# A change to a kernel

A Trainium2 kernel in raw Bass for eight cores. Each change is traced through the code before it is run; then its result is given, and at the end why.

## The inputs

The reference program's inputs, by name, type and shape, before any split over the cores:

~~~text
L0_attn_x: float32 [8, 2048, 1024]
L0_attn_W_kv: float32 [1024, 256]
L0_attn_g_kv: float32 [256]
L0_attn_W_kdec: float32 [256, 1024]
L0_attn_W_vdec: float32 [256, 1024]
L0_attn_W_q: float32 [1024, 512]
L0_attn_W_qdec: float32 [512, 1024]
L0_attn_W_krope: float32 [1024, 512]
L0_attn_W_qrope: float32 [512, 512]
L0_attn_W_o: float32 [1024, 1024]
L0_ffn_wqkv: float32 [2, 1024, 1536]
L0_ffn_q_scale: float32 [2, 64]
L0_ffn_k_scale: float32 [2, 64]
L0_ffn_wo: float32 [2, 512, 1024]
L0_ffn_ln_g: float32 [2, 1024]
L0_ffn_ln_b: float32 [2, 1024]
L0_ffn_w1: float32 [2, 1024, 5460]
L0_ffn_b1: float32 [2, 5460]
L0_ffn_w2: float32 [2, 2730, 1024]
L0_ffn_b2: float32 [2, 1024]
~~~

## The kernel

This version passes the check below. Parts that the changes do not touch are left out, as marked.

~~~python
import itertools
import numpy as np
import ml_dtypes
import concourse.bass as bass
import concourse.mybir as mybir
from concourse.bass_utils import run_bass_kernel_spmd
F32 = mybir.dt.float32
BF16 = mybir.dt.bfloat16
AF = mybir.ActivationFunctionType
ALU = mybir.AluOpType
AX = mybir.AxisListType
T = 2048
D = 1024
NCH = 8
MLA_SCALE = 1.0 / float(np.sqrt(96.0))
HID = 2730
NHC = 22
GA_ROW = 64
WINDOW = 512
QK_SCALE = 8.0
NEG = -1.0e30
SLACK = 60.0
def _host_constants():
# ... lines 24 to 46 left out
    c["c_rope"] = np.stack([np.tile(np.cos(fr), (8, 1)),
                            np.concatenate([np.tile(-np.sin(fr), (4, 1)), np.tile(np.sin(fr), (4, 1))])]
# ... lines 49 to 63 left out
def vap(h, col_off, dims):
    a = h if isinstance(h, bass.AP) else h.ap()
    return bass.AP(a.tensor, a.offset + col_off, [list(a.ap[0])] + [list(d) for d in dims])
def build_program():
    nc = bass.Bass("TRN2", target_bir_lowering=False)
    sems = {}
    def S(name):
        if name not in sems:
            sems[name] = nc.alloc_semaphore(name=name)
        return sems[name]
    xT_in = nc.dram_tensor("xT", [D, T], F32, kind="ExternalInput").ap()
    out_t = nc.dram_tensor("out", [D, T], F32, kind="ExternalOutput").ap()
# ... lines 76 to 83 left out
    W = {k: nc.dram_tensor(k, v, F32, kind="ExternalInput").ap() for k, v in wshapes.items()}
    C = {}
    for k, arr in _host_constants().items():
        dt = BF16 if arr.dtype == ml_dtypes.bfloat16 else F32
        C[k] = nc.dram_tensor(k, list(arr.shape), dt, kind="ExternalInput").ap()
    kc_hbm = nc.dram_tensor("kc_scratch", [8, 128, T], BF16, kind="Internal").ap()
    qx_hbm = nc.dram_tensor("qx_scratch", [8, 128, T], BF16, kind="Internal").ap()
    kr_hbm = nc.dram_tensor("kr_scratch", [4, 128, T], BF16, kind="Internal").ap()
    qr_hbm = nc.dram_tensor("qr_scratch", [4, 128, T], BF16, kind="Internal").ap()
    v_hbm = nc.dram_tensor("v_scratch", [16, 128, 1024], BF16, kind="Internal").ap()
    at_hbm = nc.dram_tensor("at_scratch", [D, T], BF16, kind="Internal").ap()
    P1 = nc.alloc_psum_tensor("P1", [128, 2048], F32)
    P2 = nc.alloc_psum_tensor("P2", [128, 1024], F32)
    P3 = nc.alloc_psum_tensor("P3", [128, 1024], F32)
    def bank(q):
        if q < 4:
            return P1[:, q * 512:(q + 1) * 512]
        if q < 6:
            return P2[:, (q - 4) * 512:(q - 3) * 512]
        return P3[:, (q - 6) * 512:(q - 5) * 512]
    def region(off, size, names):
        out, end = [], off + size
        for nm, shape, dt in names:
            out.append(nc.alloc_sbuf_tensor_at(nm, list(shape), dt, offset=off))
            off += int(np.prod(shape[1:])) * mybir.dt.size(dt)
        assert off <= end, (names[0][0], off, end)
        return out
    CO_AT = (nc.sbuf_base + 63) & ~63
    id_bf, mask2, bones, sel, onesf, pcol, bnd, tri = region(CO_AT, 2688, [
        ("id_bf", [128, 128], BF16), ("mask2", [128, 256], BF16), ("bones", [128, 64], BF16),
        ("sel", [128, 128], BF16), ("onesf", [128, 128], F32), ("pcol", [128, 152], F32),
        ("bnd", [128, 24], F32), ("tri", [128, 128], BF16)])
    Y_AT = CO_AT + 2688
    XB_AT = Y_AT + 65600
# ... lines 118 to 120 left out
    QW_AT = R3_AT + 16384
    WO_AT = QW_AT + 24576
# ... lines 123 to 161 left out
    (QW,) = region(QW_AT, 24576, [("QW", [128, 8 * 1536], BF16)])
    (WO,) = region(WO_AT, 8192, [("WO", [128, 4 * 1024], BF16)])
# ... lines 164 to 183 left out
    def xbsh(c, lo, n):
        o = c * (T + 1) + lo + (0 if c >= 4 else 1)
        return XB[:, o:o + n]
    def xbc(c, lo, n):
        o = c * (T + 1) + lo + 1
        return XB[:, o:o + n]
    fplan = []
    fwait = []
    def fput(ev):
        fplan.append(ev)
        for it in fwait:
            it[0] -= 1
        while fwait and min(fwait)[0] <= 0:
            it = min(fwait)
            fwait.remove(it)
            fplan.append(it[2])
    def flater(units, ev):
        fwait.append([units, len(fplan) + 0.01 * len(fwait), ev])
    def f_stats(b):
        fplan.append(("lsum0", b))
        fplan.append(("lst0", b))
    def f_first(b, norm):
        for i, ev in enumerate((("kv", b, 0), ("kv", b, 1), ("qc", b, 0), ("qc", b, 1), ("qc", b, 2),
                                ("kvs", b), ("qc", b, 3))):
            fput(ev)
            if norm is not None and i in (2, 6):
                fplan.append(("lap0", norm, i // 4))
        for m in range(4):
            fput(("kr", b, m))
            flater(2, ("rad", "kr", b, m))
            if norm is not None and m % 2:
                fplan.append(("lap0", norm, 2 + m // 2))
        flater(3, ("nb", 0, b))
    def f_second(b, norm):
        for m in range(4):
            fput(("qr", b, m))
            flater(2, ("rad", "qr", b, m))
            if norm is not None:
                fplan.append(("lap0", norm, m))
        flater(3, ("nb", 1, b))
# ... lines 224 to 237 left out
    def f_content(ty, ms):
        for m in ms:
            for b in range(4):
                fput((("kc", "qx")[ty], m, b))
            flater(6, ("nb", 2 + ty, m))
    def f_v(g):
        for tt in range(16):
            fput(("v", g, tt))
# ... lines 246 to 253 left out
    while fwait:
        it = min(fwait)
        fwait.remove(it)
        fplan.append(it[2])
# ... lines 258 to 262 left out
    for ev in fplan:
# ... lines 264 to 272 left out
        elif k in ("kr", "qr"):
            r = rope_no[ev] = len(rope_no)
            done = [("rt_v", r + 1)]
        elif k in ("kc", "qx"):
# ... lines 277 to 287 left out
    FU = len(sems_of)
    nb_use = [fuse[ev] for ev in fplan if ev[0] == "nb"]
    def nb_pieces(ev):
        ty, i = ev[1], ev[2]
        if ty < 2:
            return [(("kr", "qr")[ty], i, m) for m in range(4)]
        return [(("kc", "qx")[ty - 2], i, b) for b in range(4)]
    group_of = {}
    for ev in fplan:
        if ev[0] == "nb":
            for j, pc_ in enumerate(nb_pieces(ev)):
                group_of[pc_] = (nb_no[ev], j)
    def nb_col(ev):
        ty, i = ev[1], ev[2]
        return (0, 4, 8, 16)[ty] + i
    ph_heads = {(0, 0): (0, 1, 2, 3, 4), (0, 1): (5, 6), (1, 0): (7, 8, 9, 10), (1, 1): (11, 12, 13, 14, 15)}
    ph_slots = {(0, 0): 80, (0, 1): 44, (1, 0): 80, (1, 1): 80}
    mitems = []
    for ph in ((0, 0), (0, 1), (1, 0), (1, 1)):
        for h in ph_heads[ph]:
            for qb in range(4):
                for kp in range(2 * qb + 2):
                    mitems.append((h, qb, kp))
    m_last = {}
    for i, (h, qb, kp) in enumerate(mitems):
        m_last[4 * h + qb] = i
    def m_tiles(i):
        h, qb, kp = mitems[i]
        out = []
        for q in range(2):
            kt = 2 * kp + q
            q0 = max(0, 128 * (kt - 4 * qb))
            out.append((kt, q0, 512 - q0, 512 if q else q0, kt >= 4 * qb))
        return out
# ... lines 322 to 326 left out
    NIT = len(items)
# ... lines 328 to 330 left out
    def item_parts(n):
        w, p, j = items[n]
        if w == 0:
            return ([(0, 0, 512, 0)], [(1, 128, 384, 128), (3, 384, 128, 0)], [(2, 256, 256, 256)])[j]
        if j == 0:
            return [(4 * w - 1, 0, 512, 0)]
        if j == 1:
            return [(4 * w, 0, 512, 0)]
        q = j - 2
        return [(4 * w - 4 + q, 0, 128 * (q + 1), 0),
                (4 * w + q + 1, 128 * (q + 1), 384 - 128 * q, 128 * (q + 1))]
    def item_mask(n):
        w, p, j = items[n]
        if w == 0:
            return ((0, 128, 1), (0, 128, 2), (256, 128, 1))[j]
        if j == 0:
            return (384, 0, 1)
        if j == 1:
            return (0, 128, 1)
        return (128 * (j - 2), 0, 2)
    def item_cols(n):
        return (256, 512) if items[n][0] == 0 and items[n][2] == 2 else (0, 512)
# ... lines 353 to 355 left out
    def put(ev, dt):
        clock[0] += dt
        plan.append(ev)
        drop()
    def drop():
        while late and min(late)[0] <= clock[0]:
            it = min(late)
            late.remove(it)
            clock[0] += it[3]
            plan.append(it[2])
    def later(after, ev, dt):
        late.append((clock[0] + after, len(plan) + 0.001 * len(late), ev, dt))
    def qk_units(b, t):
        for c in range(4):
            put(("qk", b, t, c), 1.75)
            if c == 3:
                later(3.5, ("nrm", b, t), 0.3)
                base = 7.0 if t == 0 else 13.0
                later(base, ("rope", b, t), 0.0)
                for cc in range(4):
                    later(base + 7.0 + 0.9 * cc, ("bc", b, t, cc), 0.25)
            yield None
    def v_units(b):
        for i in range(4):
            put(("v", b, i), 1.75)
            if b == 3 and i == 3:
                ln_units(0, 0.5)
            yield None
# ... lines 384 to 386 left out
    def ln_units(b, after):
        for nm, i, dt in ln_steps:
            later(after + dt, (nm, b) if i is None else (nm, b, i), 2.2 if nm == "lst" else 0.0)
    def wo_units(b):
        for m in range(8):
            put(("wo", b, m), 0.9)
            yield None
        if b == 1:
            ready = [it[0] for it in late if it[2] == ("lax", 0, 3)]
            ln_units(1, max([1.0] + [r - clock[0] + 0.1 for r in ready]))
# ... lines 397 to 402 left out
    def flush(w):
        for it in sorted(late):
            if it[2][0] in ("nrm", "rope", "bc") and it[2][1] <= w:
                late.remove(it)
                plan.append(it[2])
# ... lines 408 to 450 left out
    def ln_list(b):
        return [(nm, b) if i is None else (nm, b, i) for nm, i, dt in ln_steps]
    ln2, ln3 = ln_list(2), ln_list(3)
    s2_ln = {0: ln2[0:3], 1: ln2[3:5], 2: ln2[5:7], 4: ln2[7:8], 5: ln2[8:10], 6: ln2[10:12], 7: ln2[12:14],
             8: ln2[14:16], 9: ln3[0:3], 10: ln3[3:5], 11: ln3[5:7], 13: ln3[7:8], 14: ln3[8:10],
             15: ln3[10:12], 16: ln3[12:14], 17: ln3[14:16], 18: [("mld", None)]}
    w2_parts = (0, 4, 8, 13, 17, 22)
    mi = 0
    s2_plan = {}
    for ly in range(2):
        out = s2_plan[ly] = []
        lo_head = ph_heads[(ly, 0)][0]
        hi_head = ph_heads[(ly, 1)][-1]
        for hh in range(2):
            for hc in range(NHC):
                for blk in range(2):
                    if hh == 0:
                        for ev in s2_ln.get(2 * hc + blk, ()):
                            if ev[0] == "mld":
                                out += [("mld", lo_head), ("mld", lo_head + 1)]
                            else:
                                out.append(ev)
                    out.append(("w1", hh, hc, blk))
                if hc + 4 < NHC:
                    out.append(("d_w1", hh, hc + 4))
                if hc == 16:
                    out.append(("d_w2", hh, 0))
                if hc == 18:
                    out.append(("d_w2", hh, 1))
            hs = ph_heads[(ly, hh)]
            n1 = mi + sum(20 for h in hs)
            first, slots_n = mi, ph_slots[(ly, hh)]
            sc_done, av_done = mi, mi
            def m_av(i):
                out.append(("mav", i))
                h, qb, kp = mitems[i]
                if m_last[4 * h + qb] == i:
                    out.append(("mnm", 4 * h + qb))
                    if qb == 3 and h + 2 <= hi_head:
                        out.append(("mld", h + 2))
                    if qb == 3 and h in (11, 13):
                        out.append(("att", h // 2, None))
                    if h == 15:
                        out.append(("att", 7, qb))
            if (ly, hh) == (1, 1):
                out.append(("d_wom",))
            for slot in range(80):
                j, q = divmod(slot, 5)
                if (ly, hh) == (1, 1) and slot == 5:
                    out += [("att", c, None) for c in range(5)]
                m, blk = divmod(j, 2)
                if q == 0 and blk == 0:
                    if hh == 0 and m >= 4:
                        out.append(("d_w1", 1, m - 4))
                    if m >= 1 and m + 1 < 8:
                        out.append(("d_w2", hh, m + 1))
                out.append(("w2p", hh, m, blk, q) if q < 4 else ("w2", hh, m, blk))
                want = min(n1, first + (n1 - first) * (slot + 1) // slots_n)
                while sc_done < want:
                    out.append(("msc", sc_done))
                    if sc_done > first:
                        out.append(("mmk", sc_done - 1))
                    sc_done += 1
                    if sc_done == n1:
                        out.append(("mmk", n1 - 1))
                    if sc_done - av_done > 2:
                        m_av(av_done)
                        av_done += 1
                if sc_done == n1 and av_done < n1:
                    while av_done < n1:
                        m_av(av_done)
                        av_done += 1
                    if (ly, hh) == (0, 1):
                        out.append(("d_next",))
            mi = n1
    base_plan = plan
    plans = [base_plan + s2_plan[0], base_plan + s2_plan[1]]
    use = {}
    use_done = []
    for ev in plans[0]:
        if ev[0] in ("qk", "nrm", "bc", "v", "wo"):
            use[ev] = len(use_done)
            use_done.append(ev)
# ... lines 534 to 537 left out
    FB = len(use_done)
# ... lines 539 to 558 left out
    NST = 120
    def w1_step(hh, hc, blk):
        return 60 * hh + 2 * hc + blk
    def w2_step(hh, m, blk):
        return 60 * hh + 44 + 2 * m + blk
    mk_no = {}
    for i, (h, qb, kp) in enumerate(mitems):
        if kp >= 2 * qb:
            mk_no[i] = len(mk_no)
    ph_items, ph_blocks = {}, {}
    cnt_i = cnt_b = 0
    for ph in ((0, 0), (0, 1), (1, 0), (1, 1)):
        cnt_i += 20 * len(ph_heads[ph])
        cnt_b += 4 * len(ph_heads[ph])
        ph_items[ph], ph_blocks[ph] = cnt_i, cnt_b
    def after_front(e):
        e.wait_ge(S("fr_pe"), FU)
        e.wait_ge(S("nb_v"), 24)
        e.wait_ge(S("ce_a"), 32)
        e.wait_ge(S("ce_v"), 32)
        e.wait_ge(S("va_a"), 32)
        e.wait_ge(S("va_v"), 32)
# ... lines 581 to 586 left out
    def tensor_program(e):
        for ev in fplan:
# ... lines 589 to 685 left out
            elif kind == "nb":
# ... lines 687 to 699 left out
                mm.then_inc(S("fr_pe"), 1)
        e.wait_ge(S("bf_v"), 4)
        for i in range(4):
            e.transpose(P1[0:1, i * 128:(i + 1) * 128], nbm[:, 28 + i:29 + i],
                        id_f32[:, :]).then_inc(S("bf_pe"), 1)
        for u in range(FU - 4, FU):
            for nm, cnt in sems_of[u]:
                e.wait_ge(S(nm), cnt)
        e.wait_ge(S("bf_v"), 5)
        for l in range(2):
            e.wait_ge(S("qkvw"), 32 * (l + 1))
            for ev in plans[l]:
                kind = ev[0]
                if ev in use or kind == "lst":
                    u = use[ev] if ev in use else use[ev + (0,)]
                    if bank_free[u] is not None:
                        nm, per, cnt = bank_free[u]
                        e.wait_ge(S(nm), per * l + cnt)
                    elif l:
                        e.wait_ge(S("s2_v"), NST * l)
                    pf = P3[:, (u % 2) * 512:(u % 2) * 512 + 512]
                if kind == "qk":
                    b, t, c = ev[1:]
                    if t == 0 and c == 0:
                        if l == 0:
                            e.wait_ge(S("xc_a"), 16)
                            e.wait_ge(S("g0"), 16)
                        else:
                            e.wait_ge(S("xw_a"), (15, 16, 31, 32)[b])
                    for k in range(8):
                        o = k * 1536 + 512 * (1 - t) + c * 128
                        mm = e.matmul(pf, QW[:, o:o + 128], xbsh(k, b * 512, 512),
                                      start=(k == 0), stop=(k == 7))
                    mm.then_inc(S("fb_pe"), 1)
                elif kind == "v":
                    b, i = ev[1:]
                    for k in range(8):
                        mm = e.matmul(pf, xbsh(k, (4 * b + i) * 128, 128),
                                      QW[:, k * 1536 + 1024:k * 1536 + 1536],
                                      start=(k == 0), stop=(k == 7))
                    mm.then_inc(S("fb_pe"), 1)
                elif kind == "nrm":
                    b, t = ev[1:]
                    e.wait_ge(S("sq_g"), 32 * l + 8 * b + 4 * t + 4)
                    for c in range(4):
                        o = c * T + b * 512
                        mm = e.matmul(pf[32 * c:32 * c + 32, :], bones[:, 0:32],
                                      qkf[t][:, o:o + 512], start=True, stop=True)
                    mm.then_inc(S("fb_pe"), 1)
                elif kind == "bc":
# ... lines 750 to 752 left out
                    e.matmul(pf, sel[32 * c:32 * c + 32, :], rs[t][32 * c:32 * c + 32, :],
                             start=True, stop=True).then_inc(S("fb_pe"), 1)
                elif kind == "wo":
                    b, m = ev[1:]
                    e.wait_ge(S("wo"), 16 * (l + 1))
                    e.wait_ge(S("on_v"), 32 * l + 8 * (b + 1))
                    for p in range(4):
# ... lines 760 to 763 left out
                elif kind == "sc":
# ... lines 765 to 770 left out
                    elif l:
                        e.wait_ge(S("mx_a"), ph_items[0, 1])
                        e.wait_ge(S("mo_v"), ph_blocks[0, 1])
                    o = (n % 2) * 1024
                    parts = item_parts(n)
# ... lines 776 to 811 left out
                elif kind == "lst":
                    b = ev[1]
                    e.wait_ge(S("ls_g"), 4 * l + b + 1)
                    e.matmul(pf, onesf[:, :], acc_s[:, :], start=True, stop=True).then_inc(S("fb_pe"), 1)
                    u1 = use[("lst", b, 1)]
                    nm, per, cnt = bank_free[u1]
                    e.wait_ge(S(nm), per * l + cnt)
                    e.wait_ge(S("lq_v"), 4 * (4 * l + b + 1))
                    e.matmul(P3[:, (u1 % 2) * 512:(u1 % 2) * 512 + 512], onesf[:, :], acc_q[:, 0:512],
                             start=True, stop=True).then_inc(S("fb_pe"), 1)
                elif kind == "w1":
                    hh, hc, blk = ev[1:]
                    i = 2 * hc + blk
                    if i >= 3:
                        e.wait_ge(S("s2_v"), NST * l + w1_step(hh, 0, 0) + i - 2)
                    elif hh == 0:
                        e.wait_ge(S("ex_a"), NIT * (l + 1))
                        e.wait_ge(S("on_v"), 32 * (l + 1))
                    else:
                        e.wait_ge(S("mx_a"), ph_items[l, 0])
                        e.wait_ge(S("mo_v"), ph_blocks[l, 0])
                    ch = NHC * (2 * l + hh) + hc
                    e.wait_ge(S(f"w1s{ch % 4}"), 16 * (ch // 4 + 1))
                    tb = 2 * hh + blk
                    if hc == 0:
                        e.wait_ge(S("la_a"), 32 * l + 8 * (tb + 1))
                    nm_ = 128 if hc < NHC - 1 else HID - 128 * (NHC - 1)
                    wb = W1R[ch % 4]
                    for q in range(2 if hc < NHC - 1 else 1):
                        mw = 128 if hc < NHC - 1 else GA_ROW + nm_
                        for k in range(8):
                            mm = e.matmul(bank(2 * (i % 3) + q)[0:mw, :],
                                          wb[:, k * 256 + q * 128:k * 256 + q * 128 + mw],
                                          xbc(k, tb * 512, 512), start=(k == 0), stop=(k == 7))
                    mm.then_inc(S("w1_pe"), 1)
                elif kind in ("w2p", "w2"):
                    hh, m, blk = ev[1:4]
                    j = 2 * m + blk
                    q = ev[4] if kind == "w2p" else 4
                    ch = 8 * (2 * l + hh) + m
                    if q == 0:
                        if j == 0:
                            e.wait_ge(S("s2_v"), NST * l + w1_step(hh, NHC - 1, 1) + 1)
                        if j >= 2:
                            e.wait_ge(S("s2_v"), NST * l + w2_step(hh, 0, 0) + j - 1)
                        elif hh == 0:
                            e.wait_ge(S("lm_v"), 8 * (l + 1))
                        e.wait_ge(S(f"w2s{ch % 2}"), 16 * (ch // 2 + 1))
                    for k in range(w2_parts[q], w2_parts[q + 1]):
                        kp = 128 if k < NHC - 1 else HID - 128 * (NHC - 1)
                        mm = e.matmul(bank(6 + j % 2), W2R[ch % 2][0:kp, k * 128:k * 128 + 128],
                                      mid[0:kp, k * 1024 + blk * 512:k * 1024 + blk * 512 + 512],
                                      start=(k == 0), stop=(k == NHC - 1))
                    if q == 4:
                        mm.then_inc(S("w2_pe"), 1)
                    if l == 0 and hh == 0 and j == 0 and q == 0:
                        e.wait_ge(S("bf_v"), 10)
                        e.matmul(bank(4)[:, 0:1], onesf[0:1, :], bnd[0:1, 18:19], start=True,
                                 stop=True).then_inc(S("bb_pe"), 1)
                        e.wait_ge(S("bb_v"), 1)
                elif kind == "msc":
                    i = ev[1]
                    h, qb, kp = mitems[i]
                    if qb == 0 and kp == 0:
                        e.wait_ge(S(f"hd{h % 2}"), 112 * (h // 2 + 1))
                    if i >= 2:
                        e.wait_ge(S("mx_a"), i - 1)
                    o = (i % 2) * 1024
                    for kt, q0, nq, col, diag in m_tiles(i):
                        mm = e.matmul(P1[:, o + col:o + col + nq], kh[h % 2][:, kt * 128:kt * 128 + 128],
                                      qh[h % 2][:, qb * 512 + q0:qb * 512 + 512],
                                      start=True, stop=True)
                    mm.then_inc(S("msc_pe"), 1)
                elif kind == "mav":
                    i = ev[1]
# ... lines 887 to 917 left out
    def vector_program(e):
# ... lines 919 to 921 left out
        e.wait_ge(S("bd_v"), 1)
        e.tensor_tensor(out=qkn[:, :], in0=qkb[:, :], in1=qkn[:, :], op=ALU.max).then_inc(S("bd_v"), 1)
        e.wait_ge(S("bd_v"), 2)
        e.reduce_max(out=bnd[:, 0:4], in_=vap(qkn, 0, [(64, 4), (1, 64)]), axis=AX.X).then_inc(S("bd_v"), 1)
        e.wait_ge(S("bd_v"), 3)
        e.tensor_tensor(out=bnd[:, 4:6], in0=bnd[:, 0:2], in1=bnd[:, 2:4], op=ALU.mult).then_inc(S("bd_v"), 1)
        e.wait_ge(S("bd_v"), 4)
        e.tensor_scalar(out=bnd[:, 4:6], in0=bnd[:, 4:6], scalar1=-8.1, scalar2=SLACK,
                        op0=ALU.mult, op1=ALU.add).then_inc(S("bd_v"), 1)
        e.wait_ge(S("bd_v"), 5)
        e.tensor_scalar(out=bnd[:, 4:6], in0=bnd[:, 4:6], scalar1=0.0, scalar2=None,
                        op0=ALU.min).then_inc(S("bd_v"), 1)
        for ev in fplan:
            kind = ev[0]
# ... lines 936 to 992 left out
            elif kind in ("kc", "qx"):
# ... lines 994 to 996 left out
                if i % 2:
# ... lines 998 to 1005 left out
                    e.wait_ge(S("ce_v"), i // 2 + 1)
                    e.wait_ge(S("fr_pe"), nb_use[max(G - 2, 7)] + 1)
                    e.tensor_tensor(out=sqs[G % 2][:, j * 512:(j + 1) * 512], in0=dst, in1=dst,
                                    op=ALU.mult).then_inc(S("cq_v"), 1)
# ... lines 1010 to 1021 left out
            elif kind == "nb":
                cc = nb_col(ev)
                e.wait_ge(S("fr_pe"), u + 1)
                e.reduce_max(out=nbm[:, cc:cc + 1], in_=pf, axis=AX.X).then_inc(S("nb_v"), 1)
        e.wait_ge(S("nb_v"), 24)
        for i, (lo, n) in enumerate(((0, 4), (4, 4), (8, 8), (16, 8))):
            e.reduce_max(out=nbm[:, 28 + i:29 + i], in_=nbm[:, lo:lo + n], axis=AX.X).then_inc(S("bf_v"), 1)
        e.wait_ge(S("bf_pe"), 4)
        e.reduce_max(out=bnd[0:1, 8:12], in_=vap(P1[0:1, 0:512], 0, [(128, 4), (1, 128)]),
                     axis=AX.X).then_inc(S("bf_v"), 1)
        e.wait_ge(S("bf_v"), 5)
        e.tensor_tensor(out=bnd[0:1, 12:14], in0=bnd[0:1, 8:10], in1=bnd[0:1, 10:12],
                        op=ALU.add).then_inc(S("bf_v"), 1)
        e.wait_ge(S("bf_v"), 6)
        e.tensor_tensor(out=bnd[0:1, 14:15], in0=bnd[0:1, 12:13], in1=bnd[0:1, 13:14],
                        op=ALU.mult).then_inc(S("bf_v"), 1)
        e.wait_ge(S("bf_v"), 7)
        e.tensor_scalar(out=bnd[0:1, 14:15], in0=bnd[0:1, 14:15], scalar1=1.02, scalar2=None,
                        op0=ALU.mult).then_inc(S("bf_v"), 1)
        e.wait_ge(S("bf_a"), 2)
        e.tensor_scalar(out=bnd[0:1, 17:18], in0=bnd[0:1, 16:17], scalar1=-MLA_SCALE, scalar2=SLACK,
                        op0=ALU.mult, op1=ALU.add).then_inc(S("bf_v"), 1)
        e.wait_ge(S("bf_v"), 9)
        e.tensor_scalar(out=bnd[0:1, 18:19], in0=bnd[0:1, 17:18], scalar1=0.0, scalar2=None,
                        op0=ALU.min).then_inc(S("bf_v"), 1)
        after_front(e)
        for l in range(2):
            pc = l * 72
            for ev in plans[l]:
# ... lines 1051 to 1063 left out
                elif kind == "nrm":
                    b, t = ev[1:]
                    i = 8 * l + 2 * b + t
                    e.tensor_scalar(out=pf, in0=pf, scalar1=1e-24, scalar2=None,
                                    op0=ALU.max).then_inc(S("nm_v"), 1)
                elif kind == "rope":
                    b, t = ev[1:]
# ... lines 1071 to 1125 left out
                elif kind == "lst":
# ... lines 1127 to 1130 left out
                    e.tensor_scalar(out=mu[:, :], in0=P3[:, (u0 % 2) * 512:(u0 % 2) * 512 + 512],
                                    scalar1=1.0 / D, scalar2=None, op0=ALU.mult).then_inc(S("lm_v"), 1)
                    e.wait_ge(S("lm_v"), 2 * i + 1)
                    if i:
                        e.wait_ge(S("lz_g"), 4 * i)
# ... lines 1136 to 1139 left out
                    e.scalar_tensor_tensor(out=rstd[:, :], in0=P3[:, (u1 % 2) * 512:(u1 % 2) * 512 + 512],
                                           scalar=1.0 / D, in1=rstd[:, :], op0=ALU.mult,
                                           op1=ALU.subtract).then_inc(S("lm_v"), 1)
                elif kind == "lap":
                    b, q = ev[1:]
# ... lines 1145 to 1148 left out
                    e.tensor_tensor(out=sqr[:, (q % 2) * 1024:(q % 2) * 1024 + 1024],
                                    in0=vap(y, o, [(T + 1, 2), (1, 512)]),
                                    in1=vap(mu, 0, [(0, 2), (1, 512)]),
                                    op=ALU.subtract).then_inc(S("ld_v"), 1)
                elif kind == "w1":
                    hh, hc, blk = ev[1:]
                    i = 2 * hc + blk
                    nm_ = 128 if hc < NHC - 1 else HID - 128 * (NHC - 1)
                    e.wait_ge(S("gl_a"), 88 * l + 44 * hh + i + 1)
                    e.scalar_tensor_tensor(
                        out=mid[0:nm_, hc * 1024 + blk * 512:hc * 1024 + blk * 512 + 512],
                        in0=bank(2 * (i % 3))[0:nm_, :], scalar=pcol[0:nm_, pc + 24 + hc:pc + 25 + hc],
                        in1=glu[i % 2][0:nm_, :], op0=ALU.add, op1=ALU.mult).then_inc(S("s2_v"), 1)
                elif kind == "w2":
                    hh, m, blk = ev[1:]
                    j = 2 * m + blk
                    o = m * (T + 1) + 1 + hh * 1024 + blk * 512
                    e.wait_ge(S("w2_pe"), 32 * l + 16 * hh + j + 1)
                    e.scalar_tensor_tensor(
                        out=y[:, o:o + 512], in0=bank(6 + j % 2), scalar=pcol[:, pc + 16 + m:pc + 17 + m],
                        in1=y[:, o:o + 512], op0=ALU.add, op1=ALU.add).then_inc(S("s2_v"), 1)
                elif kind == "w2p" and (l, ev) == (0, ("w2p", 0, 0, 0, 0)):
                    e.wait_ge(S("bb_pe"), 1)
                    e.tensor_copy(out=bnd[:, 20:21], in_=bank(4)[:, 0:1]).then_inc(S("bb_v"), 1)
                elif kind == "mmk" and ev[1] in mk_no:
                    i = ev[1]
                    lo = m_tiles(i)[0][3]
                    e.wait_ge(S("mx_a"), i + 1)
                    pt = vap(pm[i % 3], lo, [(512 - lo, 2), (1, 128)])
                    e.tensor_tensor(out=pt, in0=pt, in1=vap(tri, 0, [(0, 2), (1, 128)]),
                                    op=ALU.mult).then_inc(S("mk_v"), 1)
                elif kind == "mnm":
                    n = ev[1]
# ... lines 1182 to 1193 left out
    def scalar_program(e):
        e.dma_start(out=onesf[:, :], in_=C["c_onesf"]).then_inc(S("c_on"), 16)
        e.dma_start(out=pcol[:, 0:149], in_=W["par"]).then_inc(S("c_par"), 16)
        e.dma_start(out=qkb[:, :], in_=W["qkb"]).then_inc(S("qkb"), 16)
# ... lines 1198 to 1200 left out
        for ev in fplan:
# ... lines 1202 to 1272 left out
            elif kind == "v":
                g, tt = ev[1:]
                i = v_no[ev]
                if i % 2 == 0:
# ... lines 1277 to 1281 left out
                    e.copy(out=vap(vst, tt * 64, [(1024, 4), (1, 64)]),
                           in_=pf[:, 0:256]).then_inc(S("va_a"), 1)
        e.wait_ge(S("bf_v"), 8)
        e.activation(out=bnd[0:1, 15:16], in_=bnd[0:1, 14:15], func=AF.Ln, bias=pcol[0:1, 148:149],
                     scale=1.0).then_inc(S("bf_a"), 1)
# ... lines 1287 to 1290 left out
        for l in range(2):
            pc = l * 72
            for ev in plans[l]:
# ... lines 1294 to 1314 left out
                elif kind == "sc":
# ... lines 1316 to 1320 left out
                    e.activation(out=vap(PB[n % 3], c0, [(512, 2), (1, c1 - c0)]),
                                 in_=vap(P1, (n % 2) * 1024 + c0, [(512, 2), (1, c1 - c0)]),
                                 func=AF.Exp, bias=bnd[:, 4 + l:5 + l], scale=1.0).then_inc(S("ex_a"), 1)
                elif kind == "nm":
                    pw = ev[1]
# ... lines 1326 to 1350 left out
                elif kind == "lst":
                    b = ev[1]
                    i = 4 * l + b
                    e.wait_ge(S("lm_v"), 2 * i + 2)
                    e.activation(out=rstd[:, :], in_=rstd[:, :], func=AF.Ln, bias=pcol[:, 146:147],
                                 scale=1.0).then_inc(S("ll_a"), 1)
# ... lines 1357 to 1369 left out
                elif kind == "w1":
# ... lines 1371 to 1374 left out
                    if i >= 2:
                        e.wait_ge(S("s2_v"), NST * l + w1_step(hh, 0, 0) + i - 1)
                    if hc < NHC - 1:
                        gate, g0 = bank(2 * (i % 3) + 1), 0
# ... lines 1379 to 1383 left out
                elif kind == "w2" and l == 0:
                    hh, m, blk = ev[1:]
                    o = m * (T + 1) + 1 + hh * 1024 + blk * 512
                    e.wait_ge(S("s2_v"), w2_step(hh, m, blk) + 1)
                    e.copy(out=XB[:, o:o + 512], in_=y[:, o:o + 512]).then_inc(S("xw_a"), 1)
                elif kind == "msc":
# ... lines 1390 to 1395 left out
                    if i == 0:
                        e.wait_ge(S("bb_v"), 1)
                    e.activation(out=pm[i % 3][:, lo:hi],
                                 in_=P1[:, (i % 2) * 1024 + lo:(i % 2) * 1024 + hi], func=AF.Exp,
                                 bias=bnd[:, 20:21], scale=MLA_SCALE).then_inc(S("mx_a"), 1)
                elif kind == "mnm":
                    n = ev[1]
# ... lines 1403 to 1408 left out
                    e.activation(out=dm[:, :], in_=dm[:, :], func=AF.Exp, bias=0.0,
                                 scale=-1.0).then_inc(S("md_a"), 1)
        e.wait_ge(S("s2_v"), 2 * NST)
        for i in range(32):
            blk, m = divmod(i, 8)
# ... lines 1414 to 1416 left out
    def gpsimd_program(e):
# ... lines 1418 to 1431 left out
        for ev in fplan:
            kind = ev[0]
            if kind in ("kr", "qr"):
# ... lines 1435 to 1444 left out
                    e.wait_ge(S("rq_v"), r - 3)
                e.tensor_tensor(out=fst[r % 4][:, :], in0=t1b[r % 3][:, :], in1=rotb[r % 3][:, :],
                                op=ALU.add).then_inc(S("ra_g"), 1)
                if ev == ("qr", 2, 0):
                    e.wait_ge(S("n0s_pe"), 16)
                    e.dma_start(out=wqdec[:, :], in_=W["wqdech"]).then_inc(S("wqdec"), 16)
                elif ev == ("qr", 3, 0):
                    e.wait_ge(S("fr_pe"), fuse[("kr", 3, 3)] + 1)
                    e.wait_ge(S("n0d_v"), 32)
                    for q in range(2):
                        e.dma_start(out=QW[:, q * 6144:(q + 1) * 6144],
                                    in_=W["wqkvh"][0, :, q * 6144:(q + 1) * 6144]).then_inc(S("qkvw"), 16)
            elif kind in ("kc", "qx"):
                m, b = ev[1:]
                i = piece_no[ev]
                if i % 2 == 0:
                    G, j = group_of[ev]
                    src = cst[(i // 4) % 3][:, b * 512:(b + 1) * 512]
                    e.wait_ge(S("ce_a"), i // 2 + 1)
                    e.wait_ge(S("fr_pe"), nb_use[max(G - 2, 7)] + 1)
                    e.wait_ge(S("rt_v"), 32)
                    e.tensor_tensor(out=sqs[G % 2][:, j * 512:(j + 1) * 512], in0=src, in1=src,
                                    op=ALU.mult).then_inc(S("cq_g"), 1)
        after_front(e)
        e.dma_start(out=WO[:, :], in_=W["woh"][0]).then_inc(S("wo"), 16)
        for l in range(2):
            if l:
                e.wait_ge(S("s2_v"), NST * l)
            e.memset(vap(VT, 64, [(192, 48), (1, 64)]), 1.0).then_inc(S("vn_g"), 1)
            for ev in plans[l]:
# ... lines 1475 to 1527 left out
                elif kind == "d_w2":
                    hh, m = ev[1:]
                    ch = 8 * (2 * l + hh) + m
                    if m < 2 and hh == 0:
                        e.wait_ge(S("sc_pe"), NIT * (l + 1))
                    if ch >= 2:
                        e.wait_ge(S("w2_pe"), 2 * (ch - 1))
                    e.dma_start(out=W2R[ch % 2][:, :], in_=W["w2h"][l, m]
                                ).then_inc(S(f"w2s{ch % 2}"), 16)
                elif kind == "mld" and ev[1] in (0, 7):
                    e.wait_ge(S("la_a"), 32 * (l + 1))
                    for j in range(2):
                        mo = e.memset(vap(vh[j], 64, [(128, 16), (1, 64)]), 1.0)
                    mo.then_inc(S("mon_g"), 1)
                elif kind == "d_next":
                    e.wait_ge(S("mav_pe"), ph_items[0, 1])
                    e.wait_ge(S("mo_v"), ph_blocks[0, 1])
                    for q in range(2):
                        e.dma_start(out=QW[:, q * 6144:(q + 1) * 6144],
                                    in_=W["wqkvh"][1, :, q * 6144:(q + 1) * 6144]
                                    ).then_inc(S("qkvw"), 16)
                    e.dma_start(out=WO[:, :], in_=W["woh"][1]).then_inc(S("wo"), 16)
                elif kind == "d_wom":
                    e.wait_ge(S("w1_pe"), 176)
                    e.dma_start(out=WOM[:, :], in_=W["womh"]).then_inc(S("wom"), 16)
        for i in range(32):
            blk, m = divmod(i, 8)
            o = m * (T + 1) + 1 + blk * 512
            e.wait_ge(S("fm_v"), i + 1)
            e.wait_ge(S(f"xl{i % 4}"), 16 * (i // 4 + 1))
            if i >= 4:
# ... lines 1559 to 1561 left out
    def sync_program(e):
# ... lines 1563 to 1576 left out
        for ev in fplan:
# ... lines 1578 to 1602 left out
        for l in range(2):
            if l:
                e.wait_ge(S("s2_v"), NST * l)
            for b in range(4):
                if b:
# ... lines 1608 to 1616 left out
                        e.wait_ge(S("sw"), 64 * i)
                    for q in range(4):
                        s0, d0 = (32, 0, 96, 64)[q], (0, 32, 64, 96)[q]
                        e.dma_start(out=rot[d0:d0 + 32, :], in_=raw[t][s0:s0 + 32, :]).then_inc(S("sw"), 16)
            for ev in s2_plan[l]:
                kind = ev[0]
                if kind == "mld":
                    h = ev[1]
                    j = h % 2
                    if h in (0, 1, 7, 8):
                        e.wait_ge(S("la_a"), 32 * (l + 1))
                        e.wait_ge(S("mon_g"), l + 1)
                    if h >= 2:
                        e.wait_ge(S("mav_pe"), 20 * (h - 1))
                        e.wait_ge(S(f"hd{j}"), 112 * (h // 2))
                    for dst, hc_, hr_ in ((kh, kc_hbm, kr_hbm), (qh, qx_hbm, qr_hbm)):
                        e.dma_start(out=dst[j][0:64, :], in_=hc_[h // 2, (h % 2) * 64:(h % 2) * 64 + 64, :]
                                    ).then_inc(S(f"hd{j}"), 16)
                        for q in range(2):
# ... lines 1636 to 1679 left out
    return nc
def _rows(a, n):
    m = a.shape[1]
    return np.ascontiguousarray(a.reshape(n, 128, m).transpose(1, 0, 2).reshape(128, n * m))
def _host_layout(inputs):
# ... lines 1685 to 1689 left out
    m["wkvh"] = _rows(a["W_kv"], 8)
    m["wqh"] = _rows(a["W_q"], 8)
    perm = np.arange(512).reshape(4, 4, 2, 16).transpose(0, 2, 1, 3).reshape(-1)
    m["wkropeh"] = _rows(a["W_krope"][:, perm], 8)
    m["wqropeh"] = _rows(a["W_qrope"][:, perm], 4)
    m["wkdech"] = _rows(a["W_kdec"], 2)
    m["wvdech"] = _rows(a["W_vdec"], 2)
    m["wqdech"] = _rows(a["W_qdec"], 4)
    m["womh"] = _rows(a["W_o"], 8)
    m["wqkvh"] = np.stack([_rows(g["wqkv"][l], 8) for l in range(2)])
    m["woh"] = np.stack([_rows(g["wo"][l], 4) for l in range(2)])
    pad = NHC * 128 - HID
    w1 = np.pad(g["w1"].reshape(2, D, 2, HID), ((0, 0), (0, 0), (0, 0), (0, pad)))
    w1 = w1.reshape(2, 8, 128, 2, NHC, 128).transpose(0, 4, 2, 1, 3, 5)
    w1 = w1.copy()
    w1[:, NHC - 1, :, :, 0, GA_ROW:] = w1[:, NHC - 1, :, :, 1, :128 - GA_ROW]
    m["w1h"] = np.ascontiguousarray(w1.reshape(2, NHC, 128, 8 * 256))
    w2 = np.pad(g["w2"], ((0, 0), (0, pad), (0, 0))).reshape(2, NHC, 128, 8, 128)
    m["w2h"] = np.ascontiguousarray(w2.transpose(0, 3, 2, 1, 4).reshape(2, 8, 128, NHC * 128))
    b1 = np.pad(g["b1"].reshape(2, 2, HID), ((0, 0), (0, 0), (0, pad)))
    b1[:, 1, (NHC - 1) * 128 + GA_ROW:] = b1[:, 1, (NHC - 1) * 128:NHC * 128 - GA_ROW]
    cols = []
    for l in range(2):
        for v, n in ((g["ln_g"][l], 8), (g["ln_b"][l], 8), (g["b2"][l], 8), (b1[l, 0], NHC), (b1[l, 1], NHC)):
            cols.append(v.reshape(n, 128).T)
        for v in (g["q_scale"][l], g["k_scale"][l]):
            cols.append(np.tile(v, 2)[:, None])
            cols.append(np.tile(np.roll(v, 32), 2)[:, None])
    cols.append(a["g_kv"].reshape(2, 128).T)
    cols.append(np.tile(np.array([[1e-5, 1e-6, 1e-30]], dtype=np.float32), (128, 1)))
# ... lines 1720 to 1723 left out
def kernel(**inputs):
    consts = _host_constants()
    nc = build_program()
    shared = _host_layout(inputs)
    in_maps = []
    for core in range(8):
        m = {"xT": np.ascontiguousarray(np.asarray(inputs["L0_attn_x"][core], dtype=np.float32).T)}
        m.update(shared)
        m.update(consts)
        in_maps.append(m)
    res = run_bass_kernel_spmd(nc, in_maps, core_ids=list(range(8)))
    return np.stack([np.asarray(res.results[c]["out"]).T for c in range(8)], axis=0)
~~~

## The check

Each version is built for the chip and then run in the instruction-level simulator with its race detector on. The run must end, and the outputs must be finite and agree with the reference within bounds. A version can fail by a data race, a semaphore race, a deadlock, NaN or inf, wrong values, a read of memory that it has not written, or a refusal by the build. The simulator fills memory that was never written with NaN and refuses most reads of bytes that still belong to an earlier tile. The race detector takes semaphore waits and drains, with what follows from them, as order. Queue order serves between TensorE's matmuls and transposes, except in the row-tile case below; on another engine it does not order a compute instruction's write after an earlier compute instruction's read, whatever the distance. It also counts as data races, when nothing orders them, two engines on one PSUM bank and 32-partition quadrant, reads included; two matmuls from different row tiles of one tiling mode into one bank and quadrant; and two Pool instructions in which different Q7 cores both read or both write the same 16 partitions, the cores being counted from each operand's start partition. A wait on an engine's compute instruction covers its earlier compute instructions. Most reads of SBUF or PSUM bytes last written under another tensor's name are refused, padding included.

## Change 1, to the kernel above

~~~diff
--- before.py
+++ after.py
@@ -300,8 +300,8 @@
     def nb_col(ev):
         ty, i = ev[1], ev[2]
         return (0, 4, 8, 16)[ty] + i
-    ph_heads = {(0, 0): (0, 1, 2, 3, 4), (0, 1): (5, 6), (1, 0): (7, 8, 9, 10), (1, 1): (11, 12, 13, 14, 15)}
-    ph_slots = {(0, 0): 80, (0, 1): 44, (1, 0): 80, (1, 1): 80}
+    ph_heads = {(0, 0): (0, 1, 2, 3, 4, 5), (0, 1): (), (1, 0): (6, 7, 8, 9, 10), (1, 1): (11, 12, 13, 14, 15)}
+    ph_first = (0, 6)
     mitems = []
     for ph in ((0, 0), (0, 1), (1, 0), (1, 1)):
         for h in ph_heads[ph]:
@@ -460,7 +460,7 @@
     for ly in range(2):
         out = s2_plan[ly] = []
         lo_head = ph_heads[(ly, 0)][0]
-        hi_head = ph_heads[(ly, 1)][-1]
+        hi_head = (ph_heads[(ly, 0)] + ph_heads[(ly, 1)])[-1]
         for hh in range(2):
             for hc in range(NHC):
                 for blk in range(2):
@@ -473,13 +473,15 @@
                     out.append(("w1", hh, hc, blk))
                 if hc + 4 < NHC:
                     out.append(("d_w1", hh, hc + 4))
+                if (ly, hh) == (0, 1) and hc in (3, 8, 13):
+                    out.append(("d_next", (3, 8, 13).index(hc)))
                 if hc == 16:
                     out.append(("d_w2", hh, 0))
                 if hc == 18:
                     out.append(("d_w2", hh, 1))
             hs = ph_heads[(ly, hh)]
             n1 = mi + sum(20 for h in hs)
-            first, slots_n = mi, ph_slots[(ly, hh)]
+            first = mi
             sc_done, av_done = mi, mi
             def m_av(i):
                 out.append(("mav", i))
@@ -500,12 +502,12 @@
                     out += [("att", c, None) for c in range(5)]
                 m, blk = divmod(j, 2)
                 if q == 0 and blk == 0:
+                    if m >= 1 and m + 1 < 8:
+                        out.append(("d_w2", hh, m + 1))
                     if hh == 0 and m >= 4:
                         out.append(("d_w1", 1, m - 4))
-                    if m >= 1 and m + 1 < 8:
-                        out.append(("d_w2", hh, m + 1))
                 out.append(("w2p", hh, m, blk, q) if q < 4 else ("w2", hh, m, blk))
-                want = min(n1, first + (n1 - first) * (slot + 1) // slots_n)
+                want = first + (n1 - first) * max(0, slot - 1) // 78
                 while sc_done < want:
                     out.append(("msc", sc_done))
                     if sc_done > first:
@@ -520,8 +522,6 @@
                     while av_done < n1:
                         m_av(av_done)
                         av_done += 1
-                    if (ly, hh) == (0, 1):
-                        out.append(("d_next",))
             mi = n1
     base_plan = plan
     plans = [base_plan + s2_plan[0], base_plan + s2_plan[1]]
@@ -565,9 +565,11 @@
     for i, (h, qb, kp) in enumerate(mitems):
         if kp >= 2 * qb:
             mk_no[i] = len(mk_no)
-    ph_items, ph_blocks = {}, {}
+    ph_items, ph_blocks, ph_first_item = {}, {}, {}
     cnt_i = cnt_b = 0
     for ph in ((0, 0), (0, 1), (1, 0), (1, 1)):
+        if ph_heads[ph]:
+            ph_first_item[ph] = cnt_i
         cnt_i += 20 * len(ph_heads[ph])
         cnt_b += 4 * len(ph_heads[ph])
         ph_items[ph], ph_blocks[ph] = cnt_i, cnt_b
@@ -850,13 +852,13 @@
                     q = ev[4] if kind == "w2p" else 4
                     ch = 8 * (2 * l + hh) + m
                     if q == 0:
-                        if j == 0:
-                            e.wait_ge(S("s2_v"), NST * l + w1_step(hh, NHC - 1, 1) + 1)
                         if j >= 2:
                             e.wait_ge(S("s2_v"), NST * l + w2_step(hh, 0, 0) + j - 1)
                         elif hh == 0:
                             e.wait_ge(S("lm_v"), 8 * (l + 1))
                         e.wait_ge(S(f"w2s{ch % 2}"), 16 * (ch // 2 + 1))
+                    if m == 0:
+                        e.wait_ge(S("s2_v"), NST * l + w1_step(hh, w2_parts[q + 1] - 1, blk) + 1)
                     for k in range(w2_parts[q], w2_parts[q + 1]):
                         kp = 128 if k < NHC - 1 else HID - 128 * (NHC - 1)
                         mm = e.matmul(bank(6 + j % 2), W2R[ch % 2][0:kp, k * 128:k * 128 + 128],
@@ -874,6 +876,9 @@
                     h, qb, kp = mitems[i]
                     if qb == 0 and kp == 0:
                         e.wait_ge(S(f"hd{h % 2}"), 112 * (h // 2 + 1))
+                    for hf in range(2):
+                        if (l, hf) in ph_first_item and ph_first_item[l, hf] == i:
+                            e.wait_ge(S("s2_v"), NST * l + w1_step(hf, NHC - 1, 1) + 1)
                     if i >= 2:
                         e.wait_ge(S("mx_a"), i - 1)
                     o = (i % 2) * 1024
@@ -1534,19 +1539,21 @@
                         e.wait_ge(S("w2_pe"), 2 * (ch - 1))
                     e.dma_start(out=W2R[ch % 2][:, :], in_=W["w2h"][l, m]
                                 ).then_inc(S(f"w2s{ch % 2}"), 16)
-                elif kind == "mld" and ev[1] in (0, 7):
+                elif kind == "mld" and ev[1] == ph_first[l]:
                     e.wait_ge(S("la_a"), 32 * (l + 1))
                     for j in range(2):
                         mo = e.memset(vap(vh[j], 64, [(128, 16), (1, 64)]), 1.0)
                     mo.then_inc(S("mon_g"), 1)
                 elif kind == "d_next":
+                    q = ev[1]
                     e.wait_ge(S("mav_pe"), ph_items[0, 1])
                     e.wait_ge(S("mo_v"), ph_blocks[0, 1])
-                    for q in range(2):
+                    if q < 2:
                         e.dma_start(out=QW[:, q * 6144:(q + 1) * 6144],
                                     in_=W["wqkvh"][1, :, q * 6144:(q + 1) * 6144]
                                     ).then_inc(S("qkvw"), 16)
-                    e.dma_start(out=WO[:, :], in_=W["woh"][1]).then_inc(S("wo"), 16)
+                    else:
+                        e.dma_start(out=WO[:, :], in_=W["woh"][1]).then_inc(S("wo"), 16)
                 elif kind == "d_wom":
                     e.wait_ge(S("w1_pe"), 176)
                     e.dma_start(out=WOM[:, :], in_=W["womh"]).then_inc(S("wom"), 16)
@@ -1623,7 +1630,7 @@
                 if kind == "mld":
                     h = ev[1]
                     j = h % 2
-                    if h in (0, 1, 7, 8):
+                    if h in (ph_first[l], ph_first[l] + 1):
                         e.wait_ge(S("la_a"), 32 * (l + 1))
                         e.wait_ge(S("mon_g"), l + 1)
                     if h >= 2:
~~~

### Trace

1. The hunks, in order.
   - `ph_heads` moves heads 5 and 6: phase (0,0) takes 0..5, (0,1) is empty, (1,0) takes 6..10. `ph_slots` goes and `ph_first = (0, 6)` comes.
   - `hi_head` is the last head of the joined tuples.
   - `d_next` splits into three events, after hc 3, 8 and 13 of the second half of layer 0. It touches QW, WO, `qkvw` and `wo`.
   - `slots_n` goes. In each phase `d_w2` now precedes `d_w1`. `want` becomes `first + (n1-first)*max(0, slot-1)//78`.
   - The old `d_next` append after the last mav goes.
   - `ph_first_item` is added.
   - TensorE w2/w2p: the wait for all of w1 at j == 0 is removed. A wait per part at m == 0 replaces it, on `s2_v`.
   - TensorE msc: the first item of a phase waits on `s2_v` for the last w1 step.
   - GpSimd: `mld` uses `ph_first[l]`, and `d_next` issues one DMA per event.
   - Sync: the `mld` first-head test uses `ph_first`.

2. Heads and counts. Phase (0,0) has 6 heads and 120 items, (0,1) has 0, (1,0) and (1,1) have 100 each. So `ph_items` is 120, 120, 220, 320 and `ph_blocks` is 24, 24, 44, 64. `hi_head` is 5 for layer 0 and 15 for layer 1. `mld(h+2)` therefore stops at head 5 in layer 0, and layer 1 opens with `mld` 6 and 7. Head 6 waits `mav_pe` 20*5 = 100 and `hd0` 112*3 = 336, the total of heads 0, 2 and 4. Those are already met when layer 0 ends. `msc` of head 6 waits `hd0` 112*4. The counts agree.

3. Empty phase. With `hs = ()`, `n1 = mi = first`, so `want` is `first` in every slot and the `while` bodies never run. `ph_first_item` skips (0,1), and the msc loop tests `(l, hf) in ph_first_item`. No index into an empty tuple remains, because `ph_heads[(ly, 0)][0]` is 0 or 6. This closes.

4. Pace. For 120 items: slots 0 and 1 give 0, slot 2 gives 120//78 = 1, slot 41 gives 120*40//78 = 61, slot 79 gives 120. The tail `if sc_done == n1 and av_done < n1` drains the remaining mavs at slot 79. Every item is emitted once.

5. `d_next`. It waits `mav_pe` 120 and `mo_v` 24. Both are produced in the first half of layer 0, before the second half's events on TensorE and VectorE. No cycle arises from these printed waits. Totals are still 32 on `qkvw` and 16 on `wo` for layer 1, issued as q = 0, 1, 2. Whether another buffer shares the QW bytes during the second w1 half is decided in left-out region lines, and is not settled here.

6. Order of `d_w2` and `d_w1`. `d_w2(hh, m+1)` waits `w2_pe >= 2*(ch-1)`, with ch = 8(2l+hh)+m+1. For l = 0, hh = 0, m = 4 this is 2*4 = 8, met by blocks j = 0..7, all planned before that slot. The printed wait does not depend on the `d_w1` that now follows. The handler of `d_w1` is left out.

7. Part waits for m = 0. For hh = 0, blk = 0 the values are `w1_step(0, 3, 0)+1` = 7, then 15, 25, 33 and 43. Part q reads k up to `w2_parts[q+1]-1` at column block blk. Step hc*2+blk writes that block of `mid`, and VectorE increments `s2_v` step by step, so each `mid` read is covered. For blk = 1 the values are 8, 16, 26, 34 and 44. Bank 6 in the second half: the first wait is 60+6+1 = 67, above 60, so the earlier w2 reads of banks 6 and 7 are done. This closes for `mid` and P3.

8. What else stood behind the removed wait? P1 and P2 after w1: w1 step i uses `bank(2 * (i % 3) + q)`, banks 0 to 5. The first msc writes P1 and now waits `w1_step(hf, NHC-1, 1) + 1`, which is 44 for l = 0, hf = 0. All VectorE readers of banks 0..5 are done by then, and each such step followed `gl_a`. The mavs come later on the same TensorE queue. This closes for msc and mav.

9. One more writer is in the w2 branch: under `if l == 0 and hh == 0 and j == 0 and q == 0`, `e.matmul(bank(4)[:, 0:1], onesf[0:1, :], bnd[0:1, 18:19], ...)`. Bank 4 is the gate-multiply bank of every step with i % 3 == 2. The last such step is i = 41 (hc 20, blk 1), since 42 uses bank 0 and 43 uses bank 2. Its VectorE reader is `in0=bank(2 * (i % 3))[0:nm_, :]` with nm_ = 128, so all four quadrants are read. It increments `s2_v` to 42.

10. Does anything make TensorE wait for `s2_v` 42 before that matmul? TensorE's own waits before it are as follows.
   - w1 i = 42 waits `i - 2` = 40; i = 43 waits 41, so steps 0..40 are done and step 41 is not.
   - The w2p event waits `lm_v` 8, `w2s0` 16 and `s2_v` 7.
   - Then comes `bf_v` 10, from before the layers.
   - `lm_v` reaches 8 in the `lst` of block 3, placed at s2_ln entry 13 and so long before step 41 in VectorE order.
   - `w2s0` comes from a DMA planned after hc 16 that waits `sc_pe`, a TensorE count.
   - `w1s1` for hc 21 feeds i = 42 and 43. Its DMA is planned after hc 17; the handler is left out, but its plan place precedes step 41.

11. Could another edge close it? The msc wait for 44 comes later: slots 0 and 1 yield no msc, and the bias matmul sits in slot 0. The `bb_v` wait follows the matmul. VectorE's `bb_pe` wait orders its copy and what follows it after the matmul, not the step 41 read, which comes before that wait in VectorE's queue. The old line `w1_step(hh, NHC - 1, 1) + 1` = 44 was the order for this write, and it has become 7. So the matmul's write to bank 4 column 0 and the VectorE read of bank 4 at step 41 have no order.

12. TensorE's run of w1 42, 43 and four w2p matmuls gives time in practice, but no order. The Trainium skill's PSUM page says that a TensorE write and a VectorE access to one bank and quadrant at once collide, and asks for a semaphore guard per bank. The check counts that pair as a data race.

13. Remaining places. w1 of hh = 1 waits `mx_a` 120 and `mo_v` 24 before banks 0..5. GpSimd's `memset` of `vh` at `mld` 0 and 6 is matched by Sync's `mon_g` l+1 for heads 0, 1, 6 and 7. Both agree.

14. Forecast: the build and counts look consistent, and no deadlock shows. The unordered bias matmul into bank 4 against VectorE's step 41 read holds on every schedule, because no wait joins them. It should be reported as a data race before any value is compared.

Verdict before the run: it fails with a data race (chance of passing: 6 in 100).

### Result

The version failed with a data race.

~~~text
PsumBankConflict: PSUM bank conflict (core 0): DVE READ(P2) and the earlier PE WRITE(P2) both use PSUM bank 4, partitions 0-31, and nothing orders them: the earlier instruction is PE instruction #2745 and engine DVE is only synchronized with PE instructions through #2724.
Prior Instruction I-4069 :  PE Matmult out=[dt.float32@P2_set:[[1024, 128], [1, 1]]] in=[dt.float32@bnd_49_set+18:[[24, 1], [1, 1]], dt.float32@onesf_47_set:[[128, 1], [1, 128]]] start_tensor_calc=True stop_tensor_calc=True tile_size=(32, 128) tile_position=(0, 0)  update:S[bb_pe]++1
Current Instruction I-13254 : DVE TensorScalarPtr out=[dt.bfloat16@mid_118_set+20992:[[22528, 128], [1, 512]]] in=[dt.float32@P2_set:[[1024, 128], [1, 512]], dt.float32@pcol_48_set+44:[[152, 128], [1, 1]], dt.bfloat16@glu1_122_set:[[512, 128], [1, 512]]] op0=AluOpType.add reverse0=False op1=AluOpType.mult reverse1=False apply_transpose=False is_tensor_scalar_addr=False is_scalar_tensor_tensor=True is_tensor_tensor_scan=False negate_second_output=False  update:S[s2_v]++1
~~~

## Trying a fix

Steps 9 to 11 found this. PE #2745 is the bias matmul. DVE writes `mid` at 20992 = 20*1024+512, which is w1 step 41. PE #2724 ends that step's matmuls: 16 for hc 21, 4 for w2p and the bias make 21. A wait for `s2_v` 42 restores the order.

~~~diff
--- before.py
+++ after.py
@@ -868,4 +868,5 @@
                         mm.then_inc(S("w2_pe"), 1)
                     if l == 0 and hh == 0 and j == 0 and q == 0:
+                        e.wait_ge(S("s2_v"), w1_step(0, NHC - 2, 1) + 1)
                         e.wait_ge(S("bf_v"), 10)
                         e.matmul(bank(4)[:, 0:1], onesf[0:1, :], bnd[0:1, 18:19], start=True,
~~~

`w1_step(0, NHC - 2, 1) + 1` is 42, so the last bank 4 read precedes the bias write. Step 41 needs only matmuls issued earlier, so no cycle arises, and the per-part waits stay. The next w1 phase and `msc` have their own waits. The remaining risk is a hidden second fault, most likely the earlier `d_next` writing QW or WO bytes that another buffer shares. Chance of passing: 85 in 100.

The patched version passed the check.

The run confirms that waiting for `s2_v` 42 closes the conflict; the patched version was not run on a chip. The patch cures the fault at its place. The added wait stands in front of the bias matmul alone. The `bb_v` wait after it already held parts 1 to 4 until VectorE had finished w1 step 43, because VectorE's copy that increments `bb_v` follows that step in its queue. The forecast's risk of bytes shared with QW or WO was a guess at left-out region lines, and nothing was reported there.

## Why change 1 failed

The deciding rule comes from the check and the Trainium skill's PSUM page: two engines on one bank and quadrant need an order. Before change 1 the slot-0 wait, `w1_step(hh, NHC - 1, 1) + 1` = 44, supplied it, along with the order for the `mid` reads.

On a chip an overlap raises `PSUM_COLLISION` and can corrupt the read, and a late read gets an overwritten column 0. Whether timing would allow it was not run.

The trace in hindsight. Steps 9 to 11 decided it, and they hold.

Step 12's clause that the run of matmuls "gives time in practice" is not borne out: the message names the PE write as the earlier access and step 41's read as the current one, so in the simulated run the read did not come first.

The part values 7, 15, 25, 33, 43 and 8, 16, 26, 34, 44 recount, as do 61 at slot 41 and the 100 and 336 of head 6.

Step 10's place for the last `lst` rests on the omitted `ln_steps`, and its `d_w1` handler is omitted too. Step 1's "In each phase" is too wide: the swapped `d_w1` line runs only where `hh == 0`, so the order changes only in the first half of each layer. Step 5 left open whether another buffer shares bytes with QW. The patched version keeps the three `d_next` events and passed, so the check found no fault there; the region lines themselves are not shown.

To carry over. When one early semaphore wait is split into smaller waits per operand, list every later instruction, on that engine or behind a wait on it, that relied on the old count, including a one-off matmul into a PSUM bank, and recheck the last reader of that bank.
